# A change to a kernel

A Trainium2 kernel in raw Bass. Each change is traced through the code before it is run; then its result is given, and at the end why.

## The inputs

From the reference program:

~~~python
kernel_name = 'mk_decoder_preln_d1_seqx_r4_2af991'
~~~

The reference program's inputs, by name, type and shape:

~~~text
x: float32 [4, 512, 512]
ctx_2048: float32 [4, 64, 512]
L0_attn_Wq: float32 [2048, 512]
L0_attn_Wk: float32 [2048, 512]
L0_attn_Wv: float32 [2048, 512]
L0_attn_Wa: float32 [16, 512]
L0_attn_Wb: float32 [16, 512]
L0_attn_Wg: float32 [2048, 512]
L0_attn_Wo: float32 [512, 2048]
L0_attn_cw_q: float32 [2048, 4]
L0_attn_cb_q: float32 [2048]
L0_attn_cw_k: float32 [2048, 4]
L0_attn_cb_k: float32 [2048]
L0_attn_cw_v: float32 [2048, 4]
L0_attn_cb_v: float32 [2048]
L0_attn_A_log: float32 [16]
L0_attn_dt_bias: float32 [16]
L0_attn_norm_w: float32 [2048]
L0_xattn_Wq: float32 [512, 512]
L0_xattn_bq: float32 [512]
L0_xattn_Wkv: float32 [512, 1024]
L0_xattn_bkv: float32 [1024]
L0_xattn_Wp: float32 [512, 512]
L0_xattn_bp: float32 [512]
L0_ffn_ln1_w: float32 [512]
L0_ffn_ln2_w: float32 [512]
L0_ffn_wq: float32 [512, 2048]
L0_ffn_wk: float32 [512, 512]
L0_ffn_wv: float32 [512, 512]
L0_ffn_wo: float32 [2048, 512]
L0_ffn_qnorm_w: float32 [2048]
L0_ffn_knorm_w: float32 [512]
L0_ffn_router_w: float32 [512, 8]
L0_ffn_router_bias: float32 [8]
L0_ffn_wg: float32 [8, 512, 256]
L0_ffn_wu: float32 [8, 512, 256]
L0_ffn_wd: float32 [8, 256, 512]
~~~

## The kernel

This version passes the check below. Parts that the changes do not touch are left out, as marked.

~~~python
from contextlib import ExitStack
import concourse.bass as bass
from concourse import mybir
ALU = mybir.AluOpType
ACT = mybir.ActivationFunctionType
AX = mybir.AxisListType
F32 = mybir.dt.float32
F32R = mybir.dt.float32r
BF16 = mybir.dt.bfloat16
P = 128
B, SEQ, DIM = 4, 512, 512
TOK = B * SEQ
TILES = TOK // P
KT = DIM // P
CH = SEQ // P
# ... lines 16 to 30 left out
def bc(col, n):
    return col.unsqueeze(2).to_broadcast([col.shape[0], col.shape[1], n])
# ... lines 33 to 37 left out
    def sem(name):
        held.append(nc.alloc_semaphore(f"{prefix}_{name}"))
        return held[-1]
# ... lines 41 to 47 left out
def front(nc, x_dram, ctx_dram, X, A, const_dram, parts, ptab, wo, wraw, kf, vi, vs, rows_dram):
    with ExitStack() as ctx:
        sem = semaphores(nc, ctx, "fr")
        def sb(n, s, d=F32):
            return ctx.enter_context(nc.sbuf_tensor(f"fr_{n}", s, d))
        G2 = 2 * HEADS
        cst = sb("cst", [P, 3 * P])
        ident = cst[:, C_ID:C_ID + P]
        ones = sb("ones", [P, P])
        xnT = sb("xnT", [P, KT, TOK])
        xt = sb("xt", [P, 2, CH, DIM])
# ... lines 59 to 71 left out
        gsh = [P, B, CH, HEADS]
        z, az, rz, ez, lz = (sb(n, gsh) for n in ("z", "az", "rz", "ez", "lz"))
        beta = sb("beta", gsh)
        sums = sb("sums", [P, HEADS, TILES])
        rows = sb("rows", [P, 2, P])
# ... lines 77 to 85 left out
        Z = [ctx.enter_context(nc.psum_tensor(f"fr_Z{k}", [P, DIM], F32)) for k in range(8)]
        psT = Z[0:2]
# ... lines 88 to 96 left out
        cx_in, wk_in, wv_in, bias_in, w_in = (sem(x) for x in ("cx_in", "wk_in", "wv_in", "bias_in", "w_in"))
# ... lines 98 to 102 left out
        summed, sums_turned, rows_ready, rows_out = sem("summed"), sem("sums_turned"), sem("rows_ready"), sem("rows_out")
        cx_turned, cxT_ready, k_sum, v_sum, kf_taken, step = (sem(x) for x in ("cxt", "cxT", "ksum", "vsum", "kf", "step"))
# ... lines 105 to 108 left out
            def load_x(b):
                sp.dma_start(xt[:, b % 2], x_dram[b * SEQ:(b + 1) * SEQ, :].rearrange("(t p) d -> p t d", p=P)).then_inc(x_in[b % 2], 16)
# ... lines 111 to 254 left out
            def then(ins):
                n[0] += 1
                ins.then_inc(step, 1)
                dve.wait_ge(step, n[0])
# ... lines 259 to 353 left out
SB = 16
BK = B * (P // SB)
# ... lines 356 to 359 left out
def delta_heads(nc, xn_parts, A, const_dram, ptab, wo, wraw, osq, og_dram, lo_dram, images_dram, rows_dram):
    with ExitStack() as ctx:
        sem = semaphores(nc, ctx, "gd")
        def sb(n, s, d=F32):
            return ctx.enter_context(nc.sbuf_tensor(f"gd_{n}", s, d))
        cst = sb("cst", [P, 3 * P])
        ident, later, levels = cst[:, 0:P], cst[:, P:2 * P], cst[:, 2 * P:3 * P]
# ... lines 367 to 389 left out
        diag, row_sums, gap, D = (wo[:, 3, s * BN:(s + 1) * BN].rearrange("p (b t) -> p b t", b=B) for s in range(4))
# ... lines 391 to 397 left out
        R = sb("R", [P, B, P])
# ... lines 399 to 406 left out
        blank = sb("blank", [BK, SB, SB])
# ... lines 408 to 417 left out
        cst_in, w_in, image_in, wo_in = sem("cst_in"), sem("w_in"), sem("image_in"), sem("wo_in")
# ... lines 419 to 433 left out
        y_sum, y_ready, wup, w_ready, tup, t_next = (sem(x) for x in ("ysum", "y", "wup", "w", "tup", "t"))
# ... lines 435 to 442 left out
        STEPS = SB - 1
        def slots(eng, slot):
            slot(-1, 1, False, False, False, True, True)
            slot(-1, 2, False, False, True, True, True)
            slot(-1, 3, False, True, True, True, True)
            with eng.Fori(0, LAST) as i:
                for c in range(CH):
                    slot(i, c, True, True, True, True, True)
            for c in range(CH):
                slot(LAST, c, True, c < CH - 1, c < CH - 2, c < CH - 3, False)
# ... lines 453 to 476 left out
            def store(i, c):
                sp.wait_ge(og_ready, i * CH + c + 2)
                dst = og_dram[bass.ds(i * P, P), :].rearrange("p (b c t) -> p c b t", b=B, c=CH)[:, c]
                sp.dma_start(dst, og[:, c % 2, :].rearrange("p (b t) -> p b t", b=B)).then_inc(og_out[c % 2], 16)
# ... lines 481 to 1037 left out
def delta_out(nc, A, X, x_dram, const_dram, osq, wo, kf, vi, vs, wp, kbd, vq, bqb, bpb, xres, rstd, mean, og_dram):
    with ExitStack() as ctx:
        sem = semaphores(nc, ctx, "go")
        def sb(n, s, d=F32):
            return ctx.enter_context(nc.sbuf_tensor(f"go_{n}", s, d))
        ident = sb("ident", [P, P])
# ... lines 1044 to 1048 left out
        rs = sb("rs", [P, B, CH])
# ... lines 1050 to 1055 left out
        psY = [ctx.enter_context(nc.psum_tensor(f"go_psY{k}", [P, DIM], F32)) for k in range(2)]
        cst_in, eps_set, tile_in, x_in, xw_in = sem("cst_in"), sem("eps_set"), [sem("tile_in0"), sem("tile_in1")], sem("x_in"), sem("xw_in")
        turned, w_lead, copied, root_done, rs_ready = (sem(x) for x in ("turned", "w_lead", "copied", "root", "rs"))
        lead, rest, y_sum, y_ready = (sem(x) for x in ("lead", "rest", "y_sum", "y_ready"))
# ... lines 1060 to 1066 left out
        def tiles(eng, slot):
            for s in range(2):
                slot(s, 0, s, True)
            with eng.Fori(1, TILES // 2 - 1) as i:
                for s in range(2):
                    slot(i * 2 + s, i, s, True)
            slot(TILES - 2, TILES // 2 - 1, 0, True)
            slot(TILES - 1, TILES // 2 - 1, 1, False)
# ... lines 1075 to 1080 left out
        def _(sp):
            def load(t, s):
                sp.dma_start(ogt[:, s], og_tiles[:, :, bass.ds(t * P, P)]).then_inc(tile_in[s], 16)
# ... lines 1084 to 1099 left out
        def _(pool):
# ... lines 1101 to 1105 left out
            for j in range(GH):
                rows = slice(j * XD, (j + 1) * XD)
                nc.gpsimd.tensor_copy(kbd[rows, 0, :, j * KEYS:(j + 1) * KEYS], kT[rows, :, :]).then_inc(part_ready, 1)
            pool.wait_ge(part_ready, GH)
            for j in range(GH):
                rows = slice(j * XD, (j + 1) * XD)
# ... lines 1112 to 1229 left out
def stage_attn(nc, I, const_dram, wo, kf, vi, vs, osq, og_dram, lo_dram, images_dram, rows_dram):
    A = {k[len("L0_attn_"):]: v for k, v in I.items() if k.startswith("L0_attn_")}
    X = {k[len("L0_xattn_"):]: v for k, v in I.items() if k.startswith("L0_xattn_")}
    with ExitStack() as ctx:
        parts = [ctx.enter_context(nc.sbuf_tensor(f"xn_{n}", [P, KT, TOK], F32R)) for n in ("lead", "rest")]
        ptab = ctx.enter_context(nc.sbuf_tensor("ptab", [P, HEADS, PW], F32))
        wraw = wo[:, 0, :].rearrange("p (j n) -> p j n", j=4)
# ... lines 1237 to 1244 stand in the diff
GH = XH // GR
QMAX, PMAX, SMIN = 127.0, 255.0, 1e-8
LN_PMAX = 5.541263545158426
def cross_tiles(nc, X, const_dram, xres, rstd, mean, wp, kbd, vq, bqb, bpb, ahead, xs_dram, out_dram):
    with ExitStack() as ctx:
        sem = semaphores(nc, ctx, "xt")
        def sb(n, s, d=F32):
            return ctx.enter_context(nc.sbuf_tensor(f"xt_{n}", s, d))
        ident = sb("ident", [P, P])
        identb = sb("identb", [P, P], BF16)
        wq = sb("wq", [P, KT, DIM])
        xt = sb("xt", [P, 2, DIM])
# ... lines 1257 to 1270 left out
        sums = sb("sums", [P, 2, XH])
        rec = sb("rec", [P, XH])
# ... lines 1273 to 1279 stand in the diff
        psT = ctx.enter_context(nc.psum_tensor("xt_T", [P, DIM], F32))
        psQ = ctx.enter_context(nc.psum_tensor("xt_Q", [P, DIM], F32))
        psTb = psT[:, :].bitcast(BF16)
        ahead_in = sem("ahead_in")
        blank_set, blank_out = sem("blank_set"), sem("blank_out")
        wq_in = sem("wq_in")
        ident_in, ident_ready, out_done = sem("ident_in"), sem("identb"), [sem("out0"), sem("out1")]
# ... lines 1287 to 1290 left out
        rec_ready, o_ready, o_turned, oT_ready, y_sum, bias_ready, y_ready, st_ready = (
# ... lines 1292 to 1294 left out
        def tiles(eng, slot):
            last = TILES - 1
            slot(0, 0, 0, last)
            with eng.Fori(0, (TILES - 4) // 2) as i:
                slot(i * 2 + 1, i, 1, 3)
                slot(i * 2 + 2, i + 1, 0, 3)
            for t in range(TILES - 3, TILES):
                slot(t, t // 2, t % 2, last - t)
        def first(t):
            return isinstance(t, int) and t == 0
        @block.sync
        def _(sp):
            sp.dma_start(ident[:, :], const_dram[:, C_ID:C_ID + P]).then_inc(ident_in, 16)
            sp.dma_start(wq[:, :, :], X["Wq"].rearrange("(k p) n -> p k n", p=P)).then_inc(wq_in, 16)
            for dst, src in ahead:
# ... lines 1310 to 1321 stand in the diff
                sp.wait_ge(out_done[s], 16 + 8 * TILES)
        @block.gpsimd
        def _(pool):
            def fetch(t, par):
                nc.gpsimd.tensor_tensor(xt[:, par, :], xres[:, bass.ds(t, 1), :].rearrange("p o d -> p (o d)"), bpb[:, :], ALU.add).then_inc(bias_ready, 1)
            def slot(t, i, s, left):
                if left > 0:
# ... lines 1329 to 1334 stand in the diff
        @block.tensor
        def _(pe):
# ... lines 1337 to 1592 left out
EXPERTS, INNER = 8, 256
# ... lines 1594 to 1599 left out
def self_project(nc, F, x_dram, const_dram, rope_dram, weights, xn_dram, qk_dram, v_dram, qk_last):
    with ExitStack() as ctx:
        sem = semaphores(nc, ctx, "sp")
        def sb(n, s, d=F32):
            return ctx.enter_context(nc.sbuf_tensor(f"sp_{n}", s, d))
# ... lines 1605 to 1607 left out
        ident = sb("ident", [P, P])
# ... lines 1609 to 1612 left out
        xt = sb("xt", [P, 2, DIM])
        xn = sb("xn", [P, 2, DIM])
        hn = sb("hn", [P, DIM])
        hT = sb("hT", [P, KT, P])
# ... lines 1617 to 1639 left out
        q_sum, k_sum, v_sum, sq_done, ss_done, root_q, root_k, rq_ready, rk_ready = (
            sem(x) for x in ("qsum", "ksum", "vsum", "sq", "ss", "rootq", "rootk", "rq", "rk"))
# ... lines 1642 to 1647 left out
        def tiles(eng, slot):
            for c in range(CH):
                slot(c, 0, c, c == 0, CH)
            with eng.Fori(1, B - 1) as b:
                for c in range(CH):
                    slot(b * CH + c, b, c, False, CH)
            for c in range(CH):
                slot(TILES - CH + c, B - 1, c, False, CH - 1 - c)
# ... lines 1656 to 1659 left out
            def load(b, c):
                sp.dma_start(xt[:, c % 2, :], rows(x_dram, b, c)).then_inc(x_in[c % 2], 16)
# ... lines 1662 to 1695 left out
        def _(pe):
# ... lines 1697 to 1721 left out
            def second(t):
# ... lines 1723 to 1932 left out
class Route:
    def __init__(self, nc, ctx):
        def sb(n, s, d=F32):
            return ctx.enter_context(nc.sbuf_tensor(f"ro_{n}", s, d))
# ... lines 1937 to 1945 stand in the diff
        self.ms, self.rs, self.eps, self.half = sb("ms", [P, CH]), sb("rs", [P, CH]), sb("eps", [P, CH]), sb("half", [P, CH])
# ... lines 1947 to 1952 stand in the diff
        self.pick = sb("pick", [P, 2, TILES, EXPERTS])
# ... lines 1954 to 1959 stand in the diff
    then(nc.vector.tensor_scalar(R.ex[:], R.ex[:], 1.0, None, ALU.add))
    then(nc.vector.reciprocal(R.sig[:, R.tiles(r), :], R.ex[:]))
    then(nc.vector.tensor_tensor(R.key[:], R.sig[:, R.tiles(r), :], R.per_expert(R.rb[:, :]), ALU.add))
def pick_expert(nc, then, R, r, turn):
# ... lines 1964 to 1974 stand in the diff
        to = R.off[:, i + 1, :] if i + 1 < CH else R.count[:, :]
        then(nc.vector.tensor_tensor(to, R.off[:, i, :], totals[:, i, :], ALU.add))
    then(nc.vector.tensor_tensor(R.place[:, R.tiles(r), :], R.off[:], within, ALU.add))
def expert_rows(nc, then, R, r):
    then(nc.vector.tensor_tensor(R.key[:], R.place[:, R.tiles(r), :], R.per_expert(R.first_row[:, :]), ALU.add))
# ... lines 1980 to 1986 stand in the diff
            return ctx.enter_context(nc.sbuf_tensor(f"sa_{n}", s, d))
        ident, xt = R.ident, R.x1
# ... lines 1989 to 1997 left out
        sums = sb("sums", [P, 2, CH])
# ... lines 1999 to 2005 left out
        def part(buffer, h, rest):
# ... lines 2007 to 2015 left out
        y_sum, x1_ready = sem("ysum"), sem("x1")
        route_in, set_up, sq_done, eps_added, rs_ready, h2_ready, h_turned, hT_ready, logits, ex_done = (
# ... lines 2018 to 2023 stand in the diff
            return bass.ds(b * SEQ, SEQ)
        @block.sync
        def _(sp):
            def load_queries(b, g, lo=0, hi=QG, done=None):
                hs = slice(g * QG + lo, g * QG + hi)
                sp.dma_start(qT[:, hs, :], qk_dram[bass.ds(b, 1), hs].rearrange("o h p t -> p (o h) t")).then_inc(done or q_in[g], 16)
            def load_keys(b, lo=0, hi=KV, done=k_in):
                sp.dma_start(kT[:, lo:hi, :], qk_dram[bass.ds(b, 1), HEADS + lo:HEADS + hi].rearrange("o h p t -> p (o h) t")).then_inc(done, 16)
            def load_values(b):
# ... lines 2033 to 2056 stand in the diff
            sp.dma_start(neg[:, :], const_dram[:, C_NEG:C_NEG + P]).then_inc(cst_in, 16)
            load_keys(0, 1, KV)
# ... lines 2059 to 2075 left out
        def _(pe):
            def scores(b, h):
# ... lines 2078 to 2081 left out
                for r, (bank, tiles) in enumerate(S_BANKS):
                    pe.wait_ge(exp_done, n * 3 + r + 1)
                    for i, col in tiles:
                        w = (i + 1) * P
                        rows = slice(i * P, (i + 1) * P)
# ... lines 2087 to 2131 left out
            for b in range(B):
# ... lines 2133 to 2147 left out
                for h in range(HEADS):
# ... lines 2149 to 2160 left out
                    if b >= 1:
# ... lines 2162 to 2169 left out
                            turn_rows(b - 1, 2)
                            turn_rows(b - 1, 3)
# ... lines 2172 to 2178 stand in the diff
            def exps(n, par):
                for r, (bank, tiles) in enumerate(S_BANKS):
# ... lines 2181 to 2201 left out
            def lead_o(b, h):
# ... lines 2203 to 2206 left out
                nc.scalar.copy(part(o_parts, h, 0), qT[:, h, :]).then_inc(leads, 1)
            def square(r, i):
                if i == 0 and r == 0:
                    act.wait_ge(qk_last, 16)
# ... lines 2211 to 2220 stand in the diff
                if b == 0:
                    act.wait_ge(k_first, 16)
# ... lines 2223 to 2256 left out
        def _(pool):
# ... lines 2258 to 2263 left out
            for h in range(HEADS):
# ... lines 2265 to 2271 left out
                nc.gpsimd.tensor_tensor(wo_parts[1][:, h, :], raw, wo_parts[0][:, h, :].bitcast(F32), ALU.subtract).then_inc(wo_ready, 1)
            pool.wait_ge(set_up, 2 * EXPERTS + 3)
            for r in range(B - 1):
                pool.wait_ge(sq_done, (r + 1) * CH)
# ... lines 2276 to 2281 stand in the diff
                        n = r * CH + i
                        nc.gpsimd.indirect_dma_start(xs_dram, bass.IndirectOffsetOnAxis(R.row_i[:, j, n:n + 1], 0), R.h2[:, i, :], None).then_inc(R.sent, 16)
        @block.vector
        def _(dve):
# ... lines 2286 to 2326 left out
            def then(ins):
                done[0] += 1
                ins.then_inc(step, 1)
                dve.wait_ge(step, done[0])
# ... lines 2331 to 2336 left out
            def batch(b, more):
# ... lines 2338 to 2348 left out
                for h in range(2, HEADS):
                    rest_o(b, h)
                    if b >= 1:
# ... lines 2352 to 2377 stand in the diff
                    split(b + 1)
                dve.wait_ge(x_in, b * 16 + 16)
                for i in range(CH):
                    dve.wait_ge(y_sum, b * CH + i + 1)
                    nc.vector.tensor_tensor(xt[:, i, :], Bk[Y_BANKS[i]][:, :], xt[:, i, :], ALU.add).then_inc(x1_ready, 1)
            split(0)
# ... lines 2384 to 2409 stand in the diff
        owner = sb("owner", [P, MT])
# ... lines 2411 to 2444 stand in the diff
        def _(sp):
            for e in range(EXPERTS):
# ... lines 2447 to 2484 stand in the diff
            pool.wait_ge(order_set, 1)
            nc.gpsimd.tensor_copy(order[:, :], order_i[:, :]).then_inc(order_set, 1)
            pool.wait_ge(sq_done, CH)
# ... lines 2488 to 2510 stand in the diff
                nc.scalar.activation(squares[:, i, :], R.x1[:, i, :], ACT.Square, scale=DIM ** -0.5, accum_out=R.ms[:, i:i + 1]).then_inc(sq_done, 1)
            act.wait_ge(R.sent, 16 * 2 * CH * last)
# ... lines 2513 to 2526 stand in the diff
                    act.wait_ge(a_ready, j)
                nc.scalar.activation(sg[:, :], psG[j % 2][:, 0:INNER], ACT.Silu).then_inc(silu_done, 1)
# ... lines 2529 to 2532 left out
        def _(pe):
# ... lines 2534 to 2542 left out
            mm.then_inc(logits, 1)
            pe.wait_ge(chosen, 1)
# ... lines 2545 to 2555 stand in the diff
                if j >= 2:
                    pe.wait_ge(y_ready, j - 1)
# ... lines 2558 to 2591 left out
        def _(dve):
            n = [0]
            def then(ins):
# ... lines 2595 to 2602 stand in the diff
                then(nc.vector.tensor_scalar(count[:, :], count[:, :], MAGIC, MAGIC, ALU.add, ALU.subtract))
                then(nc.vector.tensor_copy(used[:, 0, :], count[:, :]))
                for l, d in enumerate((1, 2, 4)):
# ... lines 2606 to 2609 left out
                then(nc.vector.tensor_tensor(after[:], used[:, 1].unsqueeze(1).to_broadcast(msh), bc(order[:, :], EXPERTS), ALU.is_le))
                then(nc.vector.tensor_reduce(owner[:, :], after[:], AX.X, ALU.add))
# ... lines 2612 to 2638 stand in the diff
                                        R.ln2[:, :].unsqueeze(2).to_broadcast([P, KT, P]), ALU.mult).then_inc(h_weighed, 1)
            dve.wait_ge(ex_done, 1)
            score_keys(nc, then, R, last)
            pick_expert(nc, then, R, last, 0)
# ... lines 2643 to 2655 stand in the diff
                    dve.wait_ge(gu_sum, j - 1)
                nc.vector.tensor_tensor(hT[:, j % 2], psT[j % 2][:, :].rearrange("p (k n) -> p k n", k=KT),
                                        R.ln2[:, :].unsqueeze(2).to_broadcast([P, KT, P]), ALU.mult).then_inc(hT_ready, 1)
# ... lines 2659 to 2662 left out
            for j in range(MT):
                if j + 1 < MT:
                    copy_rows(j + 1)
                dve.wait_ge(silu_done, j + 1)
# ... lines 2667 to 2683 stand in the diff
def stage_self(nc, I, x_dram, const_dram, rope_dram, weights, xn_dram, qk_dram, v_dram, qk_last):
    F = {k[len("L0_ffn_"):]: v for k, v in I.items() if k.startswith("L0_ffn_")}
    self_project(nc, F, x_dram, const_dram, rope_dram, weights, xn_dram, qk_dram, v_dram, qk_last)
def build(nc, I, out):
# ... lines 2688 to 2696 stand in the diff
    A = {k[len("L0_attn_"):]: v for k, v in I.items() if k.startswith("L0_attn_")}
    X = {k[len("L0_xattn_"):]: v for k, v in I.items() if k.startswith("L0_xattn_")}
    outer = ExitStack()
    qk_last = semaphores(nc, outer, "qk")("last")
    with ExitStack() as ctx:
        held = ctx.enter_context(ExitStack())
        def kept(n, s, d=F32):
            return held.enter_context(nc.sbuf_tensor(f"x_{n}", s, d, side="right"))
# ... lines 2705 to 2717 left out
        cross_tiles(nc, X, I["const"], xres, rstd, mean, wp, kbd, vq, bqb, bpb, ahead, xs_dram, xb_dram)
        held.close()
        stage_self(nc, I, xb_dram, I["const"], I["rope"], weights, xn_dram, qk_dram, v_dram, qk_last)
# ... lines 2721 to 2728 stand in the diff
    r = np.arange(P)
# ... lines 2730 to 2748 left out
def kernel(**inputs):
# ... lines 2750 to 2753 left out
    arrays, I = {}, {}
    def give(name, a):
        arrays[f"in_{name}"] = a
        I[name] = nc.dram_tensor(f"in_{name}", a.shape, mybir.dt.from_np(a.dtype), kind="ExternalInput").ap()
# ... lines 2758 to 2766 left out
    got = run(nc, [arrays], core_ids=[0]).results[0]["out"]
    return got.reshape(B, SEQ, DIM)
~~~

## The check

Each version is built for the chip and then run in the instruction-level simulator with its race detector on. The run must end, and the outputs must be finite and agree with the reference within bounds. A version can fail by a data race, a semaphore race, a deadlock, NaN or inf, wrong values, a read of memory that it has not written, or a refusal by the build. The simulator fills memory that was never written with NaN and refuses most reads of bytes that still belong to an earlier tile. The race detector takes semaphore waits and drains, with what follows from them, as order. Queue order serves between TensorE's matmuls and transposes, except in the row-tile case below; on another engine it does not order a compute instruction's write after an earlier compute instruction's read, whatever the distance. It also counts as data races, when nothing orders them, two engines on one PSUM bank and 32-partition quadrant, reads included; two matmuls from different row tiles of one tiling mode into one bank and quadrant; and two Pool instructions in which different Q7 cores both read or both write the same 16 partitions, the cores being counted from each operand's start partition. A wait on an engine's compute instruction covers its earlier compute instructions. Most reads of SBUF or PSUM bytes last written under another tensor's name are refused, padding included.

## Change 1, to the kernel above

~~~diff
--- before.py
+++ after.py
@@ -1237,8 +1237,10 @@
         front(nc, I["x"], I["ctx_2048"], X, A, const_dram, parts, ptab, wo, wraw, kf, vi, vs, rows_dram)
         delta_heads(nc, parts, A, const_dram, ptab, wo, wraw, osq, og_dram, lo_dram, images_dram, rows_dram)
 XH, XD = 16, 32
-XS_ROWS = 8 * TOK
-XS_STEP = XS_ROWS // TILES
+XS_STEP = 8 * TOK // TILES
+XS_ROWS = 8 * TOK + P
+ROW = DIM + 16
+AT_ID, AT_FIRST, AT_SHARE = DIM, DIM + 1, DIM + 2
 KEYS = 256
 KTL = KEYS // P
 GR = DIM // P
@@ -1273,7 +1275,7 @@
         o = sb("o", [P, XH, XD])
         oT = sb("oT", [P, GR, P])
         y = sb("y", [P, 2, DIM])
-        blank = sb("blank", [P, DIM])
+        blank = sb("blank", [P, ROW])
         psS = [ctx.enter_context(nc.psum_tensor(f"xt_S{k}", [P, GH, KEYS], F32)) for k in range(2)]
         psP = ctx.enter_context(nc.psum_tensor("xt_P", [P, GH * KTL, P], BF16))
         psO = ctx.enter_context(nc.psum_tensor("xt_O", [P, XH, XD], F32))
@@ -1310,12 +1312,13 @@
                 sp.dma_start(dst, src).then_inc(ahead_in, 16)
             def slot(t, i, s, left):
                 sp.dma_start(xs_dram[bass.ds(t * XS_STEP, XS_STEP), :].rearrange("(j p) d -> p j d", p=P),
-                             blank[:, :].unsqueeze(1).to_broadcast([P, XS_STEP // P, DIM])).then_inc(blank_out, 16)
+                             blank[:, :].unsqueeze(1).to_broadcast([P, XS_STEP // P, ROW])).then_inc(blank_out, 16)
                 sp.wait_ge(y_ready, t + 2)
                 sp.dma_start(out_dram[bass.ds(t * P, P), :], y[:, s, :]).then_inc(out_done[s], 16)
-            sp.wait_ge(blank_set, 1)
+            sp.wait_ge(blank_set, 2)
+            sp.dma_start(xs_dram[XS_ROWS - P:XS_ROWS, :], blank[:, :]).then_inc(blank_out, 16)
             tiles(sp, slot)
-            sp.wait_ge(blank_out, 16 * TILES)
+            sp.wait_ge(blank_out, 16 * TILES + 16)
             if ahead:
                 sp.wait_ge(ahead_in, 16 * len(ahead))
             for s in range(2):
@@ -1329,6 +1332,8 @@
                     pool.wait_ge(y_ready, t + 1)
                     fetch(t + 1, 1 - s)
             nc.gpsimd.memset(blank[:, :], 0.0).then_inc(blank_set, 1)
+            pool.wait_ge(blank_set, 1)
+            nc.gpsimd.iota(blank[:, AT_ID:AT_ID + 1].bitcast(mybir.dt.int32), [[1, 1]], base=TOK, channel_multiplier=1).then_inc(blank_set, 1)
             pool.wait_ge(ident_in, 16)
             fetch(0, 0)
             tiles(pool, slot)
@@ -1937,9 +1942,9 @@
         I32 = mybir.dt.int32
         self.ident, self.upper, self.ones = sb("ident", [P, P]), sb("upper", [P, P]), sb("ones", [P, P])
         self.x1 = sb("x1", [P, CH, DIM])
-        self.h2 = sb("h2", [P, CH, DIM])
+        self.h2 = sb("h2", [P, CH, ROW])
         sem = semaphores(nc, ctx, "ro")
-        self.x1_out, self.sent = sem("x1_out"), sem("sent")
+        self.base_out, self.sent = sem("base_out"), sem("sent")
         self.hT = sb("hT", [P, 2, KT, P])
         self.ln2, self.rw, self.rb = sb("ln2", [P, KT]), sb("rw", [P, KT, EXPERTS]), sb("rb", [P, EXPERTS])
         self.rank, self.first_row = sb("rank", [P, EXPERTS]), sb("first_row", [P, EXPERTS])
@@ -1947,6 +1952,7 @@
         self.shape = [P, CH, EXPERTS]
         self.ex, self.key, self.eq, self.two, self.off = (sb(n, self.shape) for n in ("ex", "key", "eq", "two", "off"))
         self.top = sb("top", [P, CH])
+        self.total = sb("total", [P, CH])
         self.row = sb("row", [P, 2, CH])
         self.row_i = sb("row_i", [P, 2, TILES], I32)
         self.sig, self.place = sb("sig", [P, TILES, EXPERTS]), sb("place", [P, TILES, EXPERTS])
@@ -1954,6 +1960,8 @@
         self.count = sb("count", [P, EXPERTS])
     def tiles(self, r):
         return slice(r * CH, (r + 1) * CH)
+    def extra(self, at):
+        return self.h2[:, :, at:at + 1].rearrange("p t o -> p (t o)")
     def per_expert(self, v):
         return v.unsqueeze(1).to_broadcast(self.shape)
 def score_keys(nc, then, R, r):
@@ -1964,11 +1972,20 @@
     then(nc.vector.tensor_reduce(R.top[:, :], R.key[:], AX.X, ALU.max))
     then(nc.vector.tensor_tensor(R.eq[:], R.key[:], bc(R.top[:, :], EXPERTS), ALU.is_equal))
     then(nc.vector.tensor_tensor(R.eq[:], R.eq[:], R.per_expert(R.rank[:, :]), ALU.mult))
-    then(nc.vector.tensor_reduce(R.top[:, :], R.eq[:], AX.X, ALU.max))
-    then(nc.vector.tensor_tensor(R.pick[:, turn, R.tiles(r), :], R.eq[:], bc(R.top[:, :], EXPERTS), ALU.is_equal))
+    best = R.extra(AT_FIRST) if turn == 0 else R.top[:, :]
+    then(nc.vector.tensor_reduce(best, R.eq[:], AX.X, ALU.max))
+    then(nc.vector.tensor_tensor(R.pick[:, turn, R.tiles(r), :], R.eq[:], bc(best, EXPERTS), ALU.is_equal))
 def drop_expert(nc, then, R, r):
     then(nc.vector.tensor_scalar(R.eq[:], R.pick[:, 0, R.tiles(r), :], -1e30, None, ALU.mult))
     then(nc.vector.tensor_tensor(R.key[:], R.key[:], R.eq[:], ALU.add))
+def shares(nc, then, R, r):
+    for turn in range(2):
+        then(nc.vector.tensor_tensor(R.eq[:], R.pick[:, turn, R.tiles(r), :], R.sig[:, R.tiles(r), :], ALU.mult))
+        then(nc.vector.tensor_reduce(R.row[:, turn, :], R.eq[:], AX.X, ALU.add))
+    then(nc.vector.tensor_tensor(R.total[:, :], R.row[:, 0, :], R.row[:, 1, :], ALU.add))
+    then(nc.vector.reciprocal(R.total[:, :], R.total[:, :]))
+    for turn in range(2):
+        then(nc.vector.tensor_tensor(R.extra(AT_SHARE + turn), R.row[:, turn, :], R.total[:, :], ALU.mult))
 def places(nc, then, R, r, totals, within):
     then(nc.vector.tensor_copy(R.off[:, 0, :], R.count[:, :]))
     for i in range(CH):
@@ -1980,7 +1997,7 @@
     for turn in range(2):
         then(nc.vector.tensor_tensor(R.eq[:], R.pick[:, turn, R.tiles(r), :], R.key[:], ALU.mult))
         then(nc.vector.tensor_reduce(R.row[:, turn, :], R.eq[:], AX.X, ALU.add))
-def self_attention(nc, F, R, const_dram, xn_dram, qk_dram, v_dram, x1_dram, xs_dram, qk_last):
+def self_attention(nc, F, R, const_dram, xn_dram, qk_dram, v_dram, xb_dram, acc_dram, xs_dram, qk_last):
     with ExitStack() as ctx:
         sem = semaphores(nc, ctx, "sa")
         def sb(n, s, d=F32):
@@ -2018,6 +2035,7 @@
             sem(x) for x in ("route_in", "set_up", "sq", "eps_added", "rs", "h2", "h_turned", "hT", "logits", "ex"))
         step, chosen, ranked, routed = (sem(x) for x in ("step", "chosen", "ranked", "routed"))
         k_first, q_first = sem("k_first"), sem("q_first")
+        xb_in, base_added, marked = [sem("xb_in0"), sem("xb_in1")], sem("base_added"), sem("marked")
         block = ctx.enter_context(nc.Block())
         Y_BANKS = (3, 4, 5, 6)
         def cols(b):
@@ -2033,24 +2051,32 @@
                 sp.dma_start(v[:, :, :], v_dram[cols(b), :].rearrange("(t p) d -> p t d", p=P)).then_inc(v_in, 16)
             def load_residual(b):
                 sp.dma_start(xt[:, :, :], xn_dram[cols(b), :].rearrange("(t p) d -> p t d", p=P)).then_inc(x_in, 16)
+            def load_base(r, i):
+                sp.dma_start(R.hT[:, i % 2].rearrange("p k n -> p (k n)"), xb_dram[bass.ds(r * SEQ + i * P, P), :]).then_inc(xb_in[i % 2], 16)
             def batch(b, more):
+                if b >= 1:
+                    r = b - 1
+                    if r == 0:
+                        sp.wait_ge(qk_last, 16)
+                    else:
+                        sp.wait_ge(logits, r)
+                    load_base(r, 0)
+                    load_base(r, 1)
+                    for i in range(CH):
+                        sp.wait_ge(base_added, r * CH + i + 1)
+                        sp.dma_start(acc_dram[bass.ds(r * SEQ + i * P, P), :], xt[:, i, :]).then_inc(R.base_out, 16)
+                        if i + 2 < CH:
+                            load_base(r, i + 2)
+                    sp.wait_ge(R.base_out, (r + 1) * CH * 16)
+                    load_residual(b)
                 if more:
                     sp.wait_ge(s_sum, (b + 1) * HEADS * 3)
-                    if b + 1 == B - 1:
-                        sp.wait_ge(qk_last, 16)
                     load_keys(b + 1)
                     for g in range(HEADS // QG):
                         sp.wait_ge(rests, b * HEADS + (g + 1) * QG)
                         if g == 0:
                             load_values(b + 1)
                         load_queries(b + 1, g)
-                for i in range(CH):
-                    sp.wait_ge(x1_ready, b * CH + i + 1 + CH)
-                    sp.dma_start(x1_dram[bass.ds(b * SEQ + i * P, P), :], xt[:, i, :]).then_inc(R.x1_out, 16)
-                if more:
-                    sp.wait_ge(R.x1_out, (b + 1) * CH * 16)
-                    sp.wait_ge(h2_ready, (b + 1) * CH)
-                    load_residual(b + 1)
             load_keys(0, 0, 1, k_first)
             load_queries(0, 0, 0, 2, q_first)
             sp.dma_start(ident[:, :], const_dram[:, C_ID:C_ID + P]).then_inc(cst_in, 16)
@@ -2172,7 +2198,7 @@
                         elif h == 5:
                             route(b - 1, 2)
                             route(b - 1, 3)
-                        elif h == 11:
+                        elif h == 9:
                             ranks(b - 1)
         @block.scalar
         def _(act):
@@ -2211,10 +2237,10 @@
                 elif i == 0:
                     act.wait_ge(R.sent, 16 * 2 * CH * r)
                 act.wait_ge(x1_ready, r * CH + i + 1 + CH)
-                nc.scalar.activation(R.h2[:, i, :], xt[:, i, :], ACT.Square, scale=DIM ** -0.5, accum_out=R.ms[:, i:i + 1]).then_inc(sq_done, 1)
+                nc.scalar.activation(R.h2[:, i, 0:DIM], xt[:, i, :], ACT.Square, scale=DIM ** -0.5, accum_out=R.ms[:, i:i + 1]).then_inc(sq_done, 1)
             def scale_rows(r, i):
                 act.wait_ge(rs_ready, r + 1)
-                nc.scalar.activation(R.h2[:, i, :], xt[:, i, :], ACT.Copy, scale=R.rs[:, i:i + 1]).then_inc(h2_ready, 1)
+                nc.scalar.activation(R.h2[:, i, 0:DIM], xt[:, i, :], ACT.Copy, scale=R.rs[:, i:i + 1]).then_inc(h2_ready, 1)
             act.sem_inc(exp_done, 3)
             act.sem_inc(o_ready, 2)
             for b in range(B):
@@ -2276,6 +2302,14 @@
                 nc.gpsimd.tensor_tensor(R.rs[:, :], R.ms[:, :], R.eps[:, :], ALU.add).then_inc(eps_added, 1)
                 pool.wait_ge(eps_added, r + 1)
                 nc.gpsimd.tensor_tensor(R.rs[:, :], R.rs[:, :], R.half[:, :], ALU.pow).then_inc(rs_ready, 1)
+                if r > 0:
+                    pool.wait_ge(R.sent, 16 * 2 * CH * r)
+                nc.gpsimd.iota(R.h2[:, :, AT_ID:AT_ID + 1].bitcast(mybir.dt.int32), [[P, CH], [1, 1]], base=r * SEQ, channel_multiplier=1).then_inc(marked, 1)
+                pool.wait_ge(h2_ready, (r + 1) * CH)
+                for i in range(CH):
+                    pool.wait_ge(xb_in[i % 2], (r * 2 + i // 2 + 1) * 16)
+                    nc.gpsimd.tensor_tensor(xt[:, i, :], xt[:, i, :], R.hT[:, i % 2].rearrange("p k n -> p (k n)"), ALU.add).then_inc(base_added, 1)
+                pool.wait_ge(marked, r + 1)
                 pool.wait_ge(routed, r + 1)
                 for j in range(2):
                     for i in range(CH):
@@ -2352,26 +2386,28 @@
                         r = b - 1
                         if h == 2:
                             dve.wait_ge(route_in, 16 * 5)
+                            dve.wait_ge(base_added, (r + 1) * CH)
                             weigh_rows(r, 0)
                             weigh_rows(r, 1)
                         elif h == 4:
                             weigh_rows(r, 2)
                             weigh_rows(r, 3)
-                        elif h == 8:
+                        elif h == 7:
                             dve.wait_ge(set_up, 2 * EXPERTS + 3)
                             dve.wait_ge(ex_done, r + 1)
                             score_keys(nc, then, R, r)
+                        elif h == 8:
+                            pick_expert(nc, then, R, r, 0)
+                            drop_expert(nc, then, R, r)
                         elif h == 9:
-                            pick_expert(nc, then, R, r, 0)
-                        elif h == 10:
-                            drop_expert(nc, then, R, r)
-                        elif h == 11:
                             pick_expert(nc, then, R, r, 1)
                             nc.vector.tensor_tensor(R.two[:], R.pick[:, 0, R.tiles(r), :], R.pick[:, 1, R.tiles(r), :], ALU.add).then_inc(chosen, 1)
-                        elif h == 13:
+                        elif h == 10:
+                            shares(nc, then, R, r)
+                        elif h == 11:
                             dve.wait_ge(ranked, r + 1)
                             places(nc, then, R, r, counts(1), counts(2))
-                        elif h == 14:
+                        elif h == 12:
                             expert_rows(nc, then, R, r)
                             nc.vector.tensor_copy(R.row_i[:, :, R.tiles(r)], R.row[:]).then_inc(routed, 1)
                 if more:
@@ -2384,26 +2420,18 @@
             for b in range(B):
                 batch(b, b + 1 < B)
 MT = (2 * TOK - EXPERTS) // P + EXPERTS
-def moe_sparse(nc, F, R, x_dram, x1_dram, xs_dram, y_dram, out_dram):
+SLOTS = 6
+def moe_sparse(nc, F, R, xb_dram, acc_dram, xs_dram, out_dram):
     with ExitStack() as ctx:
         sem = semaphores(nc, ctx, "ms")
         def sb(n, s, d=F32):
             return ctx.enter_context(nc.sbuf_tensor(f"ms_{n}", s, d))
         I32 = mybir.dt.int32
         ident = R.ident
-        x1 = sb("x1", [P, TILES, DIM])
-        xb = sb("xb", [P, 2, DIM])
-        gsh = [P, TILES, EXPERTS]
-        eq = sb("eq", gsh)
-        top = sb("top", [P, TILES])
-        share = sb("share", [P, 2, TILES])
+        xb = sb("xb", [P, CH, DIM])
         count = sb("count", [P, EXPERTS])
         gap = sb("gap", [P, EXPERTS])
         used = sb("used", [P, 2, EXPERTS])
-        base = sb("base", [P, EXPERTS])
-        place = sb("place", gsh)
-        where = sb("where", [P, 2, TILES])
-        slot_i = sb("slot", [P, 2, TILES], I32)
         order_i = sb("order_i", [P, MT], I32)
         order = sb("order", [P, MT])
         after = sb("after", [P, MT, EXPERTS])
@@ -2411,34 +2439,33 @@
         owner_i = sb("owner_i", [P, MT], I32)
         row = sb("row", [P, MT])
         row_i = sb("row_i", [P, MT], I32)
-        got_rows = sb("got_rows", [P, 2, 2, DIM])
+        owner_key = sb("owner_key", [P, MT])
+        part = sb("part", [P, MT, 2])
+        weight = sb("weight", [P, MT])
         wgu = sb("wgu", [P, EXPERTS, KT, 2 * INNER])
         wd = sb("wd", [P, EXPERTS, IT, DIM])
-        xr = sb("xr", [P, 2, DIM])
+        xr = sb("xr", [P, SLOTS, ROW])
         hT = sb("hT", [P, 2, KT, P])
         sg = sb("sg", [P, INNER])
         a = sb("a", [P, 2, INNER])
         aT = sb("aT", [P, 2, IT, P])
         y = sb("y", [P, 2, DIM])
-        got = got_rows[:, :, :, :]
         psT = [ctx.enter_context(nc.psum_tensor(f"ms_T{k}", [P, DIM], F32)) for k in range(2)]
         psG = [ctx.enter_context(nc.psum_tensor(f"ms_G{k}", [P, DIM], F32)) for k in range(2)]
         psY = [ctx.enter_context(nc.psum_tensor(f"ms_Y{k}", [P, DIM], F32)) for k in range(2)]
         psA = ctx.enter_context(nc.psum_tensor("ms_A", [P, IT, P], F32))
         psL = ctx.enter_context(nc.psum_tensor("ms_L", [P, 3, CH, EXPERTS], F32))
-        w_in, x1_in = sem("w_in"), sem("x1_in")
-        xb_in = [sem("xb_in0"), sem("xb_in1")]
+        w_in, xb_in = sem("w_in"), sem("xb_in")
         sq_done, eps_added, rs_ready, h2_ready, h_turned, h_weighed, logits, ex_done, order_set = (
             sem(x) for x in ("sq", "eps_added", "rs", "h2", "h_turned", "h_weighed", "logits", "ex", "order"))
-        step, chosen, ranked, routed, owned, slotted = (sem(x) for x in ("step", "chosen", "ranked", "routed", "owned", "slotted"))
+        step, chosen, ranked, routed, owned, marked = (sem(x) for x in ("step", "chosen", "ranked", "routed", "owned", "marked"))
         xr_in, xr_turned, hT_ready, gu_sum, silu_done, a_ready, a_turned, aT_ready, y_sum, y_ready = (
             sem(x) for x in ("xr_in", "xrturned", "hT", "gusum", "silu", "a", "aturned", "aT", "ysum", "y"))
-        xr_got = [sem("xr_in0"), sem("xr_in1")]
-        y_out = [sem("y_out0"), sem("y_out1")]
-        added, g_in, first_done, second_done, out_done = sem("added"), [sem("g_in0"), sem("g_in1")], sem("first"), sem("second"), sem("out")
+        xr_got = [sem(f"xr_in{k}") for k in range(SLOTS)]
+        weighted, summed, base_added, out_done = sem("weighted"), sem("summed"), sem("base_added"), sem("out")
         block = ctx.enter_context(nc.Block())
         last = B - 1
-        squares = got_rows[:, :, :, :].rearrange("p a b d -> p (a b) d")
+        squares = xr[:, :, 0:DIM]
         turns = psT + psG
         route_hT = [R.hT[:, 0], R.hT[:, 1], hT[:, 0], hT[:, 1]]
         @block.sync
@@ -2447,38 +2474,27 @@
                 for j, name in enumerate(("wg", "wu")):
                     sp.dma_start(wgu[:, e, :, j * INNER:(j + 1) * INNER], F[name][e].rearrange("(k p) n -> p k n", p=P)).then_inc(w_in, 16)
                 sp.dma_start(wd[:, e, :, :], F["wd"][e].rearrange("(k p) n -> p k n", p=P)).then_inc(w_in, 16)
+            for i in range(CH):
+                sp.dma_start(xb[:, i, :], xb_dram[(last * CH + i) * P:(last * CH + i + 1) * P, :]).then_inc(xb_in, 16)
             def load(j):
+                if j >= SLOTS:
+                    sp.wait_ge(summed, 16 * (j - SLOTS + 1))
                 at = sp.value_load(row_i[0:1, j:j + 1], min_val=0, max_val=XS_ROWS - P)
-                sp.dma_start(xr[:, j % 2, :], xs_dram[bass.ds(at, P), :]).then_inc(xr_got[j % 2], 16)
-            def load_x(t):
-                sp.dma_start(xb[:, t % 2, :], x_dram[t * P:(t + 1) * P, :]).then_inc(xb_in[t % 2], 16)
+                sp.dma_start(xr[:, j % SLOTS, :], xs_dram[bass.ds(at, P), :]).then_inc(xr_got[j % SLOTS], 16)
             sp.wait_ge(R.sent, 16 * 2 * TILES)
             sp.wait_ge(owned, 1)
             load(0)
             load(1)
-            sp.wait_ge(R.x1_out, 16 * TILES)
+            for i in range(CH):
+                sp.wait_ge(base_added, i + 1)
+                sp.dma_start(acc_dram[(last * CH + i) * P:(last * CH + i + 1) * P, :], R.x1[:, i, :]).then_inc(R.base_out, 16)
+            for j in range(2, MT):
+                sp.wait_ge(xr_turned, j - 1)
+                load(j)
+            sp.wait_ge(summed, 16 * MT)
             for b in range(B):
-                sp.dma_start(x1[:, b * CH:(b + 1) * CH, :], x1_dram[b * SEQ:(b + 1) * SEQ, :].rearrange("(t p) d -> p t d", p=P)).then_inc(x1_in, 16)
-            load_x(0)
-            load_x(1)
-            def store(j):
-                sp.wait_ge(y_ready, j + 1)
-                sp.dma_start(y_dram[j * P:(j + 1) * P, :], y[:, j % 2, :]).then_inc(y_out[j % 2], 16)
-            for j in range(MT):
-                if j + 2 < MT:
-                    sp.wait_ge(xr_turned, j + 1)
-                    load(j + 2)
-                if j + 2 < TILES:
-                    sp.wait_ge(added, j + 1)
-                    load_x(j + 2)
-                if j >= 2:
-                    store(j - 2)
-            for j in (MT - 2, MT - 1):
-                store(j)
-            for t in range(TILES):
-                sp.wait_ge(second_done, t + 1)
-                sp.dma_start(out_dram[t * P:(t + 1) * P, :], x1[:, t, :]).then_inc(out_done, 16)
-            sp.wait_ge(out_done, 16 * TILES)
+                sp.dma_start(out_dram[b * SEQ:(b + 1) * SEQ, :], acc_dram[b * SEQ:(b + 1) * SEQ, :]).then_inc(out_done, 16)
+            sp.wait_ge(out_done, 16 * B)
         @block.gpsimd
         def _(pool):
             nc.gpsimd.iota(order_i[:, :], [[1, MT]], base=0, channel_multiplier=0).then_inc(order_set, 1)
@@ -2488,23 +2504,24 @@
             nc.gpsimd.tensor_tensor(R.rs[:, :], R.ms[:, :], R.eps[:, :], ALU.add).then_inc(eps_added, 1)
             pool.wait_ge(eps_added, 1)
             nc.gpsimd.tensor_tensor(R.rs[:, :], R.rs[:, :], R.half[:, :], ALU.pow).then_inc(rs_ready, 1)
+            pool.wait_ge(R.sent, 16 * 2 * CH * last)
+            nc.gpsimd.iota(R.h2[:, :, AT_ID:AT_ID + 1].bitcast(I32), [[P, CH], [1, 1]], base=last * SEQ, channel_multiplier=1).then_inc(marked, 1)
+            pool.wait_ge(marked, 1)
             pool.wait_ge(routed, 1)
             for j in range(2):
                 for i in range(CH):
                     n = last * CH + i
                     nc.gpsimd.indirect_dma_start(xs_dram, bass.IndirectOffsetOnAxis(R.row_i[:, j, n:n + 1], 0), R.h2[:, i, :], None).then_inc(R.sent, 16)
-            pool.wait_ge(x1_in, 16 * B)
-            for t in range(TILES):
-                pool.wait_ge(xb_in[t % 2], t // 2 * 16 + 16)
-                nc.gpsimd.tensor_tensor(x1[:, t, :], x1[:, t, :], xb[:, t % 2, :], ALU.add).then_inc(added, 1)
-            pool.wait_ge(slotted, 1)
-            for s in range(2):
-                pool.wait_ge(y_out[s], (MT + 1 - s) // 2 * 16)
-            for t in range(TILES):
-                if t >= 2:
-                    pool.wait_ge(second_done, t - 1)
-                for j in range(2):
-                    nc.gpsimd.indirect_dma_start(got[:, t % 2, j, :], None, y_dram, bass.IndirectOffsetOnAxis(slot_i[:, j, t:t + 1], 0)).then_inc(g_in[t % 2], 16)
+            pool.wait_ge(xb_in, 16 * CH)
+            for i in range(CH):
+                nc.gpsimd.tensor_tensor(R.x1[:, i, :], R.x1[:, i, :], xb[:, i, :], ALU.add).then_inc(base_added, 1)
+            pool.wait_ge(R.base_out, 16 * TILES)
+            for j in range(MT):
+                if j > 0:
+                    pool.wait_ge(summed, 16 * j)
+                pool.wait_ge(y_ready, j + 1)
+                rows = xr[:, j % SLOTS, AT_ID:AT_ID + 1].bitcast(I32)
+                nc.gpsimd.indirect_dma_start(acc_dram, bass.IndirectOffsetOnAxis(rows, 0), y[:, j % 2, :], None, compute_op=ALU.add).then_inc(summed, 16)
         @block.scalar
         def _(act):
             for i in range(CH):
@@ -2513,14 +2530,15 @@
             act.wait_ge(rs_ready, 1)
             act.wait_ge(sq_done, CH)
             for i in range(CH):
-                nc.scalar.activation(R.h2[:, i, :], R.x1[:, i, :], ACT.Copy, scale=R.rs[:, i:i + 1]).then_inc(h2_ready, 1)
+                nc.scalar.activation(R.h2[:, i, 0:DIM], R.x1[:, i, :], ACT.Copy, scale=R.rs[:, i:i + 1]).then_inc(h2_ready, 1)
             act.wait_ge(logits, 1)
             nc.scalar.activation(R.ex[:], psL[:, 0], ACT.Exp, scale=-1.0).then_inc(ex_done, 1)
             def move_out(j):
                 act.wait_ge(y_sum, j + 1)
+                act.wait_ge(weighted, j + 1)
                 if j >= 2:
-                    act.wait_ge(y_out[j % 2], j // 2 * 16)
-                nc.scalar.copy(y[:, j % 2, :], psY[j % 2][:, :]).then_inc(y_ready, 1)
+                    act.wait_ge(summed, 16 * (j - 1))
+                nc.scalar.activation(y[:, j % 2, :], psY[j % 2][:, :], ACT.Copy, scale=weight[:, j:j + 1]).then_inc(y_ready, 1)
             for j in range(MT):
                 act.wait_ge(gu_sum, j + 1)
                 if j > 0:
@@ -2545,11 +2563,11 @@
             pe.matmul(psL[:, 1], R.ones[:, :], R.two[:], start=True, stop=True)
             pe.matmul(psL[:, 2], R.upper[:, :], R.two[:], start=True, stop=True).then_inc(ranked, 1)
             def turn_rows(j):
-                pe.wait_ge(xr_got[j % 2], j // 2 * 16 + 16)
+                pe.wait_ge(xr_got[j % SLOTS], j // SLOTS * 16 + 16)
                 if j >= 2:
                     pe.wait_ge(hT_ready, j - 1)
                 for k in range(KT):
-                    tr = pe.transpose(psT[j % 2][:, k * P:(k + 1) * P], xr[:, j % 2, k * P:(k + 1) * P], ident[:, :])
+                    tr = pe.transpose(psT[j % 2][:, k * P:(k + 1) * P], xr[:, j % SLOTS, k * P:(k + 1) * P], ident[:, :])
                 tr.then_inc(xr_turned, 1)
             def down(j, e):
                 pe.wait_ge(aT_ready, j + 1)
@@ -2595,8 +2613,6 @@
                 n[0] += 1
                 ins.then_inc(step, 1)
                 dve.wait_ge(step, n[0])
-            def per_expert(v):
-                return v.unsqueeze(1).to_broadcast(gsh)
             def owners():
                 msh = [P, MT, EXPERTS]
                 then(nc.vector.tensor_scalar(count[:, :], R.count[:, :], 1.0 / P, 63.5 / P, ALU.mult, ALU.add))
@@ -2612,27 +2628,18 @@
                 then(nc.vector.tensor_scalar(owner[:, :], owner[:, :], float(EXPERTS - 1), None, ALU.min))
                 then(nc.vector.tensor_copy(owner_i[:, :], owner[:, :]))
                 then(nc.vector.tensor_scalar(gap[:, :], count[:, :], -float(P), float(TOK), ALU.mult, ALU.add))
-                skipped = after[:, :, 0:EXPERTS - 1]
-                then(nc.vector.tensor_tensor(skipped, skipped, gap[:, 0:EXPERTS - 1].unsqueeze(1).to_broadcast([P, MT, EXPERTS - 1]), ALU.mult))
-                then(nc.vector.tensor_reduce(row[:, :], skipped, AX.X, ALU.add))
+                then(nc.vector.tensor_tensor(after[:], after[:], gap[:, :].unsqueeze(1).to_broadcast(msh), ALU.mult))
+                then(nc.vector.tensor_reduce(row[:, :], after[:], AX.X, ALU.add))
                 then(nc.vector.scalar_tensor_tensor(out=row[:, :], in0=order[:, :], scalar=float(P), in1=row[:, :], op0=ALU.mult, op1=ALU.add))
                 then(nc.vector.tensor_scalar(row[:, :], row[:, :], float(XS_ROWS - P), None, ALU.min))
                 nc.vector.tensor_copy(row_i[:, :], row[:, :]).then_inc(owned, 1)
-            def slots():
-                then(nc.vector.tensor_tensor(base[:, :], used[:, 1], count[:, :], ALU.subtract))
-                then(nc.vector.tensor_scalar(base[:, :], base[:, :], float(P), -1.0, ALU.mult, ALU.add))
-                then(nc.vector.tensor_tensor(place[:], R.place[:], per_expert(base[:, :]), ALU.add))
-                for turn in range(2):
-                    then(nc.vector.tensor_tensor(eq[:], R.pick[:, turn], place[:], ALU.mult))
-                    then(nc.vector.tensor_reduce(where[:, turn], eq[:], AX.X, ALU.add))
-                nc.vector.tensor_copy(slot_i[:], where[:]).then_inc(slotted, 1)
-            def shares():
-                for turn in range(2):
-                    then(nc.vector.tensor_tensor(eq[:], R.pick[:, turn], R.sig[:], ALU.mult))
-                    then(nc.vector.tensor_reduce(share[:, turn], eq[:], AX.X, ALU.add))
-                then(nc.vector.tensor_tensor(top[:, :], share[:, 0], share[:, 1], ALU.add))
-                then(nc.vector.reciprocal(top[:, :], top[:, :]))
-                then(nc.vector.tensor_tensor(share[:], share[:], top[:, :].unsqueeze(1).to_broadcast([P, 2, TILES]), ALU.mult))
+                then(nc.vector.tensor_scalar(owner_key[:, :], owner[:, :], -1.0, float(EXPERTS), ALU.mult, ALU.add))
+            def weigh(j):
+                at = xr[:, j % SLOTS]
+                for turn, same in enumerate((ALU.is_equal, ALU.not_equal)):
+                    then(nc.vector.scalar_tensor_tensor(out=part[:, j, turn:turn + 1], in0=at[:, AT_FIRST:AT_FIRST + 1], scalar=owner_key[:, j:j + 1],
+                                                        in1=at[:, AT_SHARE + turn:AT_SHARE + turn + 1], op0=same, op1=ALU.mult))
+                nc.vector.tensor_tensor(weight[:, j:j + 1], part[:, j, 0:1], part[:, j, 1:2], ALU.add).then_inc(weighted, 1)
             for i in range(CH):
                 dve.wait_ge(h_turned, i + 1)
                 nc.vector.tensor_tensor(route_hT[i], turns[i][:, :].rearrange("p (k n) -> p k n", k=KT),
@@ -2643,13 +2650,12 @@
             drop_expert(nc, then, R, last)
             pick_expert(nc, then, R, last, 1)
             nc.vector.tensor_tensor(R.two[:], R.pick[:, 0, R.tiles(last), :], R.pick[:, 1, R.tiles(last), :], ALU.add).then_inc(chosen, 1)
+            shares(nc, then, R, last)
             dve.wait_ge(ranked, 1)
             places(nc, then, R, last, psL[:, 1], psL[:, 2])
             expert_rows(nc, then, R, last)
             nc.vector.tensor_copy(R.row_i[:, :, R.tiles(last)], R.row[:]).then_inc(routed, 1)
             owners()
-            slots()
-            shares()
             def copy_rows(j):
                 dve.wait_ge(xr_turned, j + 1)
                 if j >= 2:
@@ -2667,17 +2673,10 @@
                 if j >= 2:
                     dve.wait_ge(a_turned, j - 1)
                 nc.vector.tensor_tensor(a[:, j % 2, :], psG[j % 2][:, INNER:2 * INNER], sg[:, :], ALU.mult).then_inc(a_ready, 1)
+                weigh(j)
                 if j >= 1:
                     copy_products(j - 1)
             copy_products(MT - 1)
-            for t in range(TILES):
-                dve.wait_ge(added, t + 1)
-                dve.wait_ge(g_in[t % 2], t // 2 * 32 + 32)
-                nc.vector.scalar_tensor_tensor(out=x1[:, t, :], in0=got[:, t % 2, 0, :], scalar=share[:, 0, t:t + 1], in1=x1[:, t, :],
-                                               op0=ALU.mult, op1=ALU.add).then_inc(first_done, 1)
-                dve.wait_ge(first_done, t + 1)
-                nc.vector.scalar_tensor_tensor(out=x1[:, t, :], in0=got[:, t % 2, 1, :], scalar=share[:, 1, t:t + 1], in1=x1[:, t, :],
-                                               op0=ALU.mult, op1=ALU.add).then_inc(second_done, 1)
 def projections(nc, ctx):
     return [ctx.enter_context(nc.sbuf_tensor(f"f_{n}", [P, KT, w], F32)) for n, w in
             (("wq", HEADS * DH), ("wk", KV * DH), ("wv", KV * DH))]
@@ -2688,9 +2687,9 @@
     og_dram = nc.dram_tensor("gated_outputs", (HEADS * P, TOK), F32, kind="Internal").ap()
     qk_dram = nc.dram_tensor("turned_queries_keys", (B, HEADS + KV, DH, SEQ), F32, kind="Internal").ap()
     v_dram, xn_dram = (nc.dram_tensor(n, (TOK, DIM), F32, kind="Internal").ap() for n in ("values", "normalised"))
-    xs_dram = nc.dram_tensor("expert_rows", (XS_ROWS, DIM), F32, kind="Internal").ap()
-    y_dram = nc.dram_tensor("expert_outputs", (MT * P, DIM), F32, kind="Internal").ap()
-    xb_dram, x1_dram = (nc.dram_tensor(n, (TOK, DIM), F32, kind="Internal").ap() for n in ("after_cross", "x1"))
+    xs_dram = nc.dram_tensor("expert_rows", (XS_ROWS, ROW), F32, kind="Internal").ap()
+    acc_dram = nc.dram_tensor("sums", (TOK + P, DIM), F32, kind="Internal").ap()
+    xb_dram = nc.dram_tensor("after_cross", (TOK, DIM), F32, kind="Internal").ap()
     rows_dram = nc.dram_tensor("decay_sums", (HEADS, CH, B, P), F32, kind="Internal").ap()
     lo_dram = nc.dram_tensor("triangles", (2, B, P + 1, P), F32, kind="Internal").ap()
     images_dram = [nc.dram_tensor(n, (2, B, P + 1, P), F32, kind="Internal").ap() for n in ("inverse_image", "turned_image")]
@@ -2721,8 +2720,8 @@
     F = {k[len("L0_ffn_"):]: v for k, v in I.items() if k.startswith("L0_ffn_")}
     with ExitStack() as ctx:
         R = Route(nc, ctx)
-        self_attention(nc, F, R, I["const"], xn_dram, qk_dram, v_dram, x1_dram, xs_dram, qk_last)
-        moe_sparse(nc, F, R, xb_dram, x1_dram, xs_dram, y_dram, out)
+        self_attention(nc, F, R, I["const"], xn_dram, qk_dram, v_dram, xb_dram, acc_dram, xs_dram, qk_last)
+        moe_sparse(nc, F, R, xb_dram, acc_dram, xs_dram, out)
     outer.close()
 def shape_constants():
     import numpy as np
~~~

### Trace

1. Hunks in order.
- Constants: `XS_STEP` stays 1024, `XS_ROWS` = 16512, `ROW` = 528, extra columns 512 to 515.
- `cross_tiles`: `blank` widens to `ROW`, gets an iota id column; `blank_set` waits for 2; one more `blank_out` DMA.
- `Route`: `h2` widens to `ROW`; `x1_out` becomes `base_out`; new `total`, `extra`, `shares`; `pick_expert` writes `AT_FIRST`.
- `self_attention` SP: `load_base` into `R.hT`, stores of `xt` to `acc_dram`, `load_residual(b)` moved, `qk_last` wait moved.
- PE `ranks` at h = 9; ACT writes `h2[:, i, 0:DIM]`; Pool iota, base add, `marked`; DVE routing moved earlier.
- `moe_sparse`: `xr` with 6 slots of `ROW`, `xb`, `weight`, `part`; accumulating scatter into `acc_dram`; `summed`, `weighted`; `owners` uses all gaps.
- `build`: `xs_dram` is (16512, 528), `acc_dram` is (2176, 512).

2. `blank`. Pool: memset, `pool.wait_ge(blank_set, 1)`, iota, so `blank_set` = 2 before SP reads. The memset covers all 528 columns. The 16 slot DMAs cover rows 0 to 16383, the extra one rows 16384 to 16511; total 17 × 16 = 272 = `16 * TILES + 16`. Every `xs_dram` row is written, with id 2048 + (row mod 128), because the broadcast is `(j p)`.

3. `load_base` into `R.hT`, r = 0. The DMA write waits only on `qk_last`; no earlier use of `R.hT` exists. For r = 1, `logits >= 1` covers PE's reads of `R.hT` in `route(0, 3)`. Reloads: `base_added >= r*4 + i + 1` precedes `load_base(r, i + 2)` into the slot Pool just read. `xb_in[i % 2]` targets for r = 0 are 16, 16, 32, 32, for r = 2 80, 80, 96, 96; one load is in flight per semaphore. `weigh_rows` overwrites `R.hT` after `base_added >= (r + 1) * CH`. All four orders hold.

4. `xt` in place. Pool adds after `h2_ready >= (r + 1) * CH`, which covers ACT's reads of `xt` in `square` and `scale_rows`. SP stores after `base_added`, waits `base_out >= (r + 1) * 64` with exactly that many issued, then `load_residual(b)`. The DVE add waits `x_in >= b * 16 + 16`. Is there a cycle? SP now reaches `load_keys(b + 1)` after `base_added` for r = b − 1, which needs `scale_rows(b − 1)` on ACT during batch b; those need batch b's inputs, loaded earlier. `load_keys(3)` is issued in batch 2, after the `qk_last` wait in batch 1, so the moved wait still covers it. No cycle appears in the printed lines.

5. Extra columns of `h2`, write after read. The iota waits `R.sent >= 128 r`. DVE writes `AT_FIRST` after `ex_done >= r + 1`, an ACT instruction behind `square(r, 0)`, which waited on the same `R.sent` count. The scatter waits `marked` and `routed`; `routed` follows `shares` through `then`. These writes are ordered against both the earlier and the later scatter.

6. Who writes every byte the scatter reads? The source is `R.h2[:, i, :]`, now 528 wide. Writers: ACT `R.h2[:, i, 0:DIM]` (0 to 511), iota column 512, `pick_expert` column 513, `shares` columns 514 and 515. Columns 516 to 527 have no writer in the diff. In the passing version `h2` was 512 wide and ACT's `square` wrote all of it, so no clearing was needed, and the diff, which lists every alteration, adds no memset of `h2`. `blank` got its padding cleared; `h2` did not.

7. Following step 6. `Route` allocates `ro_h2` after `front`, `delta_heads`, `delta_out`, `cross_tiles` and `self_project` have released their SBUF tensors. With `ident`, `upper`, `ones` (1536 B) and `x1` (8192 B) allocated first, `h2` holds 4 × 2112 B per partition, each row ending in 48 unwritten bytes. Those bytes either were last written under an earlier tensor's name or were never written. The check refuses such a read, "padding included". The first read is `indirect_dma_start(xs_dram, ..., R.h2[:, 0, :], None)` at r = 0, j = 0, i = 0, right after `pool.wait_ge(routed, 1)`, during batch b = 1. It happens on every schedule.

8. DVE and PE reordering. `chosen` is raised at DVE h = 9, `ranks` sits at PE h = 9, `ranked` is awaited at DVE h = 11. Before, the triple was 11, 11, 13, the same offsets. `ex_done` is now awaited at h = 7, not 8; the ACT line that raises it is left out. `R.row` is written by `shares` then `expert_rows`, each behind a `then` wait.

9. `moe_sparse`, later code. `acc_dram` rows 0 to 2047 are written by 16 stores (`base_out` = 256). Rows 2048 to 2175 have no writer, and the scatter with `compute_op=ALU.add` targets them for every blank row; the Trainium skill's page "DMA: Bandwidth & Descriptors" states that an accumulate reads its destination. That is a second read of unwritten memory, later than step 7. Ids in one tile are unique: tokens differ within an expert and blank ids differ by partition. `summed >= 16 * j` serialises the accumulates, as that page requires.

10. `xr` slots. `load(6)` waits `summed >= 16`, covering scatter 0's index read, and through `y_ready` and `weighted` the read in `weigh(0)`. `squares` now aliases `xr`; the loads follow `owned`, downstream of `sq_done`. Pool's add into `R.x1` follows `routed`, downstream of ACT's Copy reads. `move_out(j)` waits `summed >= 16 * (j - 1)` for slot `y[j % 2]`. `row` with all gaps sends unused tiles to 16384 or above, clamped to the all-blank block.

11. Build. SBUF in `moe_sparse` shrinks: `x1` (32 KiB) and `got_rows` (8 KiB) go, `xr` grows by about 8.4 KiB and `xb` by 4 KiB. `Route` grows by 272 B. The accumulate is issued from GpSimd, the queue that page names for it. The iotas write int32 views in SBUF at 4-byte offsets, legal for Pool.

12. Weighing. The semaphore counts and orders checked close. The certain fault met first is the scatter's read of `h2` columns 516 to 527, which no instruction writes under that name; the unwritten `acc_dram` spill rows rank second. If both reads were let through as NaN that never reaches the output, the version could pass. The forecast is a refused read of unwritten or stale bytes at the first scatter in `self_attention`.

Verdict before the run: it reads memory that it has not written, or goes out of bounds (chance of passing: 10 in 100).

### Result

The version read memory that it had not written, or went out of bounds.

~~~text
RuntimeError: Attempt to read data for sbuf tensor ro_h2 (id: 168) accessed memory that's potentially conflicting with
  - f_wq (line 2681, 
~~~

## Trying a fix

Steps 6 and 7 found it: `ro_h2` is the widened `h2`, whose columns 516 to 527 still hold bytes of `f_wq`, allocated at line 2681; the message is cut there. `ROW = DIM + 4` leaves only written columns. Step 9's spill rows get zeros too.

~~~diff
--- before.py
+++ after.py
@@ -1240,5 +1240,5 @@
 XS_STEP = 8 * TOK // TILES
 XS_ROWS = 8 * TOK + P
-ROW = DIM + 16
+ROW = DIM + 4
 AT_ID, AT_FIRST, AT_SHARE = DIM, DIM + 1, DIM + 2
 KEYS = 256
@@ -1248,5 +1248,5 @@
 QMAX, PMAX, SMIN = 127.0, 255.0, 1e-8
 LN_PMAX = 5.541263545158426
-def cross_tiles(nc, X, const_dram, xres, rstd, mean, wp, kbd, vq, bqb, bpb, ahead, xs_dram, out_dram):
+def cross_tiles(nc, X, const_dram, xres, rstd, mean, wp, kbd, vq, bqb, bpb, ahead, xs_dram, out_dram, acc_dram):
     with ExitStack() as ctx:
         sem = semaphores(nc, ctx, "xt")
@@ -1318,6 +1318,7 @@
             sp.wait_ge(blank_set, 2)
             sp.dma_start(xs_dram[XS_ROWS - P:XS_ROWS, :], blank[:, :]).then_inc(blank_out, 16)
+            sp.dma_start(acc_dram[TOK:TOK + P, :], blank[:, 0:DIM]).then_inc(blank_out, 16)
             tiles(sp, slot)
-            sp.wait_ge(blank_out, 16 * TILES + 16)
+            sp.wait_ge(blank_out, 16 * TILES + 32)
             if ahead:
                 sp.wait_ge(ahead_in, 16 * len(ahead))
@@ -2715,5 +2716,5 @@
         weights = projections(nc, ctx)
         ahead = [(w[:, :, :], I["L0_ffn_" + n].rearrange("(k p) n -> p k n", p=P)) for w, n in zip(weights, ("wq", "wk", "wv"))]
-        cross_tiles(nc, X, I["const"], xres, rstd, mean, wp, kbd, vq, bqb, bpb, ahead, xs_dram, xb_dram)
+        cross_tiles(nc, X, I["const"], xres, rstd, mean, wp, kbd, vq, bqb, bpb, ahead, xs_dram, xb_dram, acc_dram)
         held.close()
         stage_self(nc, I, xb_dram, I["const"], I["rope"], weights, xn_dram, qk_dram, v_dram, qk_last)
~~~

Each `h2` row ends at column 515, and id, first expert and both shares are all written before `routed` and `marked` let the scatter go. The spill rows start as zeros, and `blank_out` now reaches 18 × 16 = 288, which the last wait asks for. SBUF only shrinks. What remains is a fault that the early stop hid: in the reuse of `R.hT`, in the six slots of `xr`, or in the accumulating scatter. Chance of passing: 77 in 100.

The patched version passed the check.

The run confirms that rows of 516 columns remove the refused read; the patched version was not run on a chip. With both hunks in, the early stop turned out to hide no further fault that the check finds. The patch cures the fault by taking the unwritten columns out of `h2`, takes the padding out of `blank` and `xr` as well, and gives up only padding that no printed line uses by index. The zeroed rows 2048 to 2175 of `acc_dram` passed together with it, so no run shows that this hunk was needed.

## Why change 1 failed

The rule is the check's own: most reads of SBUF or PSUM bytes last written under another tensor's name are refused, padding included. Before the change `h2` was `DIM` wide, and ACT's Copy wrote the whole of the rows that the same scatter line reads.

By the printed code only the checker objects: the padding travels to `xs_dram` and `xr`, where the transposes use columns 0 to 511 and `weigh` and the index use 512 to 515 (not run on a chip).

The trace in hindsight. Steps 6 and 7 decided it: the writer list leaves columns 516 to 527 open. On step 7's either-or the result points to bytes of an earlier tensor: the message names `f_wq` as potentially conflicting, gives no columns and is cut there. Step 9's "second read of unwritten memory" was never met as a failure; the patched version zeroes `acc_dram` rows 2048 to 2175 along with the first repair. Those rows are not copied to `out_dram`. Step 11's "`Route` grows by 272 B" and the counts 272 and 256 recount correctly for the failing version. Steps 4, 5 and 8 rested in part on left-out ACT lines. Step 3's claim that `logits` covers `route(0, 3)` and step 10's chain from ACT's Copy reads to `routed` rested on left-out PE lines.

To carry over. When a tile is widened with extra columns and a DMA or an instruction still reads the whole row, list the writer of every column, padding included, under that tensor's name before the first read.
